# A change to a kernel

A Trainium2 kernel in raw Bass. Each change is traced through the code before it is run; then its result is given, and at the end why.

## The inputs

From the reference program:

~~~python
kernel_name = 'mk_prb_d2_jaxref_r8_09b2d6'
~~~

The reference program's inputs, by name, type and shape:

~~~text
L0_attn_x: float32 [8, 512, 128]
L0_attn_norm_w: float32 [128]
L0_attn_Wq: float32 [128, 128]
L0_attn_Wk: float32 [128, 128]
L0_attn_Wv: float32 [128, 128]
L0_attn_Wqf: float32 [8, 16]
L0_attn_Wkf: float32 [8, 16]
L0_attn_Wout: float32 [256, 128]
L0_ffn_w1_w: float32 [512, 128]
L0_ffn_w1_s: float32 [512]
L0_ffn_w2_w: float32 [512, 128]
L0_ffn_w2_s: float32 [512]
L0_ffn_h1_w: float32 [512, 512]
L0_ffn_h1_s: float32 [512]
L0_ffn_h2_w: float32 [512, 512]
L0_ffn_h2_s: float32 [512]
L0_ffn_w3_w: float32 [128, 512]
L0_ffn_w3_s: float32 [128]
L1_attn_Wq: float32 [128, 128]
L1_attn_bq: float32 [128]
L1_attn_Wk: float32 [128, 128]
L1_attn_bk: float32 [128]
L1_attn_Wv: float32 [128, 128]
L1_attn_bv: float32 [128]
L1_attn_Wo: float32 [128, 128]
L1_attn_bo: float32 [128]
L1_attn_ln_gamma: float32 [128]
L1_attn_ln_beta: float32 [128]
L1_ffn_Wg: float32 [8, 128]
L1_ffn_W1: float32 [8, 128, 512]
L1_ffn_b1: float32 [8, 512]
L1_ffn_W2: float32 [8, 512, 128]
L1_ffn_b2: float32 [8, 128]
~~~

## The kernel

This version passes the check below. Parts that the changes do not touch are left out, as marked.

~~~python
from contextlib import ExitStack
import math
import concourse.bass as bass
from concourse import mybir
F32 = mybir.dt.float32
F32R = mybir.dt.float32r
BF16 = mybir.dt.bfloat16
I32 = mybir.dt.int32
U32 = mybir.dt.uint32
ALU = mybir.AluOpType
ACT = mybir.ActivationFunctionType
AX_X = mybir.AxisListType.X
P = 128
NB, T = 8, 512
FIRST, LAST = 0, NB - 1
NT = T // P
H, D = 16, 8
G, HG = 4, 4
ROWS = 32
FC = 4
E = 8
WIN = 64
WQ = P + WIN
LIN, CAUSAL, SLIDE = range(3)
# ... lines 25 to 35 left out
SENT, PLACED = 3 * 16, HG * 16
SETUP_LOADS, FIRST_LOADS, GATE_LOADS, HIDDEN_LOADS, LATER_LOADS, EXPERT_LOADS = 5, 4, 6, 2, 17, 2
ROUTING = 6
K2 = 2
ROW = P + 2
STRIDE = NB * T + P
TILES = NB * T // P + E - 1
AFTER = E * STRIDE
REGION = AFTER + P * E
NOWHERE = 1 << 16
XB, OB, WB = 8, 4, 4
# ... lines 47 to 50 left out
GROUP = 10
PAIRS = G * GROUP
LIN_UNITS, CMAX_UNITS, CAUSAL_UNITS = tri_units("lin"), tri_units("cmax"), tri_units("causal")
SMAX_UNITS, SLIDE_UNITS = slide_units("smax"), slide_units("slide")
HALF = PAIRS // 2
# ... lines 56 to 64 left out
    return 8 if before else 0
def turned_by(d):
    return {AHEAD + HALF + 2: 0, AHEAD + PAIRS + 2: 1}.get(d)
# ... lines 68 to 73 stand in the diff
        n = a % PAIRS
        if a < PAIRS:
# ... lines 76 to 82 stand in the diff
            a += 1
        units += ["third_layer"] if d == third_at(before) else []
        units += [(SMAX_UNITS if kind == "smax" else CMAX_UNITS)[n]]
        units += ["prefix"] if d == 5 and before else []
# ... lines 87 to 93 left out
    units = []
# ... lines 95 to 106 left out
def dense_order(this, after):
    units = ["h1_0"] if after else []
# ... lines 109 to 115 left out
    units += ["h2_1"] if after else []
    units += ["h2_2"] if after else []
    units += ["hT2", "k2", "q2", "xnT2", "v2", "logits"] if this else []
# ... lines 119 to 125 stand in the diff
        return [CAUSAL_UNITS[n]] + ([f"rows{CAUSAL}_{CAUSAL_TURN[n]}"] if n in CAUSAL_TURN else [])
    for n in range(PAIRS):
# ... lines 128 to 136 stand in the diff
TIMES = {"opening": 1, "first": 1, "steady": NB - 2, "last": 1, "tail": 1}
BANKS = 7
def units_of(before, this, after):
# ... lines 140 to 143 left out
def places_of(units):
    at, done, place = 0, [0] * BANKS, {}
# ... lines 146 to 148 left out
        place[unit] = at % BANKS, done[at % BANKS]
# ... lines 150 to 172 left out
def build(nc, dram, out):
    with ExitStack() as ctx:
        def sb(name, shape, dt=F32, where=ctx):
            return where.enter_context(nc.sbuf_tensor(name, shape, dt))
        def pb(name, shape=(P, 512)):
# ... lines 178 to 191 left out
        earlier = sb("earlier_s", [P, E * E])
# ... lines 193 to 201 left out
        mrow_c, mrow_s = [sb(f"mrow_c{n}", [H * NT // 2, P], F32R) for n in range(2)], sb("mrow_s", [H * NT, P], F32R)
# ... lines 203 to 207 left out
        lg, lgs, ex, exs, gates, rank = (sb(n, [P, NT, E]) for n in ("lg", "lgs", "ex", "exs", "gates", "rank"))
        above, equal = (hrow[:, n:n + 2, :].rearrange("p a (b e) -> p (a b) e", e=E * E) for n in (0, 2))
        m1, gsum, rsum = (sb(n, [P, NT]) for n in ("m1", "gsum", "rsum"))
        gatesT = sb("gatesT_s", [P, T])
        picks, place = sb("picks", [P, NT + 1, K2 * E], BF16), sb("place", [P, NT, K2 * E])
# ... lines 213 to 219 stand in the diff
        with ExitStack() as early:
            Q1, QM, K1 = sb("Q1", [P, G, T], F32R, early), sb("QM", [P, G, T], F32R, early), sb("K1", [P, H, T], F32R, early)
# ... lines 222 to 229 left out
        late = h1T[:, :, :].rearrange("p c t -> p (c t)")
# ... lines 231 to 241 left out
        scratch = {n: nc.dram_tensor(f"slots_of_{n}", (H, ROWS, T), F32, kind="Internal").ap() for n in ("q1", "k1", "qm1", "q2", "k2")}
        sorted_rows = nc.dram_tensor("sorted_rows", (K2 * REGION, ROW), F32, kind="Internal").ap()
        counts = {
# ... lines 245 to 250 left out
            "sent_q1": SENT, "sent_k1": SENT, "sent_qm1": SENT, "sent_q2": SENT, "sent_k2": SENT,
            "slots_q1": 16, "slots_k1": PLACED, "slots_qm1": 16, "slots_q2": 16, "slots_k2": PLACED, "placed_c": 2 * PLACED, "placed_s": PLACED,
            "masked0": H // 2, "masked1": H // 2, "masked2": H // 2, "slide_edge": H // 2, "slide_middle": H // 2,
# ... lines 254 to 260 stand in the diff
            counts[f"tile_loaded{n}"] = 0
        for n in range(OB):
# ... lines 263 to 265 left out
        S = {name: ctx.enter_context(nc.semaphore(name)) for name in counts}
        def due(name, sequence, count):
            (b, ahead), each = sequence, counts[name]
            return b * each + (ahead * each + count)
        def in_bank(run, unit):
            part, b = run
# ... lines 272 to 277 left out
        def full_sem(run, unit):
            return S[f"full{PLACE[run[0]][unit][0]}"]
        def taken_sem(run, unit):
            return S[f"taken{PLACE[run[0]][unit][0]}"]
        def full_at(run, unit):
            return in_bank(run, unit) + 1
        def taken_at(run, unit):
            return in_bank(run, unit) + 1
        def bank_of(run, unit):
            return bank[PLACE[run[0]][unit][0]]
# ... lines 288 to 302 left out
        def _(sp):
# ... lines 304 to 325 left out
            for dst, src in later_loads:
                sp.dma_start(dst, src).then_inc(S["later_weights"], 16)
            sp.wait_ge(S["cleared"], 1)
            sp.dma_start(b2[0:E, :], dram["b2"]).then_inc(S["later_weights"], 16)
            assert len(later_loads) + 1 == LATER_LOADS
            def set_keys(name, cleared, parts, sem):
                sp.wait_ge(S[cleared], parts)
                for i in range(HG):
                    row = ROWS * i + 3 * D
                    sp.dma_start(slots_to[name][row:row + D, i:H:HG, :].bitcast(F32), scratch[name].rearrange("(g i) r t -> i r g t", i=HG)[i][3 * D:4 * D])\
                        .then_inc(S[sem], 16)
            def send(name, part, slots):
# ... lines 338 to 351 stand in the diff
                send(name, halves[0], (0, 2) if name in ("k1", "k2") else (0, 1))
                sp.wait_ge(taken_sem(run, name), taken_at(run, name))
                send(name, halves[1], (1,) if name in ("k1", "k2") else (2,))
            def fetch_sent(sequence, name):
                sp.wait_ge(S[f"sent_{name}"], due(f"sent_{name}", sequence, SENT))
                fetch(name)
            def place_max(run, unit, mrow, to, sem):
                sp.wait_ge(taken_sem(run, unit), taken_at(run, unit))
                n = mrow.shape[0] // HG
                for i in range(HG):
                    row = ROWS * i + 3 * D
                    sp.dma_start(to[row:row + 1, :, :].rearrange("p g (n t) -> p (g n) t", t=P).bitcast(F32),
                                 mrow[n * i:n * (i + 1), :].bitcast(F32)).then_inc(S[sem], 16)
# ... lines 365 to 367 left out
            def store(run, result_of):
                sp.wait_ge(taken_sem(run, "mixed_causal"), taken_at(run, "mixed_causal"))
                sp.dma_start(out_v[result_of], y[:, :, :]).then_inc(S["stored"], 16)
# ... lines 371 to 375 left out
            def body(run, before, this, after):
                part, b = run
# ... lines 378 to 388 left out
                if after:
                    if this:
                        sp.wait_ge(taken_sem(run, SLIDE_UNITS[-1]), taken_at(run, SLIDE_UNITS[-1]))
                    fetch_sent((b, 1), "k1")
                    fetch_sent((b, 1), "qm1")
                    fetch_sent((b, 1), "q1")
                if this:
# ... lines 396 to 406 stand in the diff
                sp.dma_start(W2[:, :, :, :].rearrange("p e c n -> p (e c) n"), dram["W2"].rearrange("e (c p) n -> p (e c) n", p=P))\
                    .then_inc(S["expert_weights"], 16)
            def load_tiles():
                sp.wait_ge(S["lists_ready"], 1)
                sp.wait_ge(S["rows_sent"], due("rows_sent", (LAST, 0), NT * K2 * 16))
# ... lines 412 to 417 stand in the diff
                    sp.dma_start(tile_rows[:, i % XB, :], sorted_rows[bass.ds(row, P), :]).then_inc(S[f"tile_loaded{i % XB}"], 16)
            set_keys("k1", "keys1_cleared", 2, "slots_set")
# ... lines 420 to 430 left out
            sp.wait_ge(S["stored"], 16 * NB)
            for n in range(OB):
                sp.wait_ge(S[f"tile_added{n}"], 16 * len(range(n, K2 * TILES, OB)))
        @block.tensor
        def _(pe):
# ... lines 436 to 467 left out
            def slide_max(run, n):
                h, parts = n // 2, []
                for j in (2 * (n % 2), 2 * (n % 2) + 1):
                    first = 0 if j == 0 else P * j - WIN
                    parts.append((WQ * (j % 2), q_part(Q1, h, P * j, P), K1[:, h, first:P * (j + 1)]))
                scores_into(run, SMAX_UNITS[n], parts)
            def causal_max(run, n):
                def part(h, j, at):
# ... lines 476 to 483 left out
            def tri_scores(run, units, keys, buf, n):
                def part(h, j, at):
# ... lines 486 to 526 left out
            def turn_causal_max(run, half):
                turn_max(run, f"causal_max{half}", mx_c[:, half, :], CMAX_UNITS[HALF * (half + 1) - 1])
# ... lines 529 to 555 left out
            def prefix(run, now):
# ... lines 557 to 564 left out
                mm.then_inc(full_sem(run, "prefix"), 1)
# ... lines 566 to 568 left out
            def pairs_stage(run, before):
                _, b = run
# ... lines 571 to 577 left out
                def beside_causal(n):
# ... lines 579 to 586 left out
                    if n == 21:
                        turn_attn(run, LIN)
                    if before and n in CAUSAL_WEIGH:
# ... lines 590 to 596 stand in the diff
                a = 0
                for d, (kind, n) in enumerate(maxima(before)):
                    while a < scores_by(before, d):
                        linear(a) if a < PAIRS else beside_causal(a - PAIRS)
# ... lines 601 to 607 left out
                    if (kind, n) == ("cmax", 0):
                        pe.wait_ge(S["slots_k2"], due("slots_k2", previous, PLACED))
                        pe.wait_ge(S["slots_q2"], due("slots_q2", previous, 16))
# ... lines 611 to 620 left out
            def slide_stage(run, before, this, after):
                _, b = run
# ... lines 623 to 662 left out
            def dense_stage(run, this, after):
                _, b = run
# ... lines 665 to 712 left out
                    project_rows(run, "logits", xnT, wgT[:, :], E)
                if after:
                    dense(run, "h2_3", h2T, hidden_b, 3)
# ... lines 716 to 723 stand in the diff
                    if n in CAUSAL_WEIGH:
                        weigh(previous, CAUSAL, CAUSAL_WEIGH[n], (SLIDE, previous))
                    if n in CAUSAL_TURN:
                        turn_heads(run, previous, CAUSAL, CAUSAL_TURN[n])
                for n in range(PAIRS):
# ... lines 729 to 742 stand in the diff
                turn_heads(run, previous, CAUSAL, 3)
                turn_attn(run, CAUSAL)
                mix_causal(run)
            def tile_turn(i):
                pe.wait_ge(S[f"tile_loaded{i % XB}"], 16 * (i // XB + 1))
                pe.transpose(tile_xT_bank(i), tile_rows[:, i % XB, 0:P], ident[:, :]).then_inc(S["tile_turned"], 1)
# ... lines 749 to 777 left out
            pe.wait_ge(S["setup_dve"], 1)
            pe.matmul(bank[BANKS - 2][:, P:2 * P], wqT, bdm, start=True, stop=True).then_inc(S["setup_pe"], 1)
# ... lines 780 to 791 stand in the diff
                pairs_stage(("steady", b), True)
                slide_stage(("steady", b), *PARTS["steady"])
                dense_stage(("steady", b), True, True)
            pairs_stage(("last", LAST), True)
# ... lines 796 to 798 left out
            for unit in UNITS["tail"][-BANKS:]:
                wait_taken(("tail", NB), unit)
            expert_tiles()
        @block.scalar
        def _(act):
            def evacuate(run, unit, to, func, scale=1.0, bias=0.0):
                act.wait_ge(full_sem(run, unit), full_at(run, unit))
# ... lines 806 to 820 left out
            def tri_unit(run, units, slot, n, func, scale, bias):
                half, u = n % 5 // 2, n % 5
# ... lines 823 to 832 left out
            def linear_stage(run, before):
                now = (run[1], 0)
                for n in range(PAIRS):
# ... lines 836 to 838 left out
                    slot = pair_slot(now, LIN, p) if n % 5 == 0 else slot_of(LIN, p)
# ... lines 840 to 845 left out
            def causal_stage(run, before):
                _, b = run
                now, previous = (b, 0), (b, -1)
                for n in range(PAIRS):
                    if before:
                        slot = pair_slot(previous, CAUSAL, n // 5, (LIN, now)) if n % 5 == 0 else slot_of(CAUSAL, n // 5)
# ... lines 852 to 856 left out
            def tail_stage(run):
                previous = (LAST, 0)
                for n in range(PAIRS):
                    slot = pair_slot(previous, CAUSAL, n // 5, (SLIDE, previous)) if n % 5 == 0 else slot_of(CAUSAL, n // 5)
                    tri_unit(run, CAUSAL_UNITS, slot, n, ACT.Exp, SCALE, 0.0)
            def slide_stage(run, before, this, after):
                _, b = run
                now, nxt, previous = (b, 0), (b, 1), (b, -1)
                other = (CAUSAL, previous) if before else (LIN, now)
                for n in range(len(SLIDE_UNITS)):
                    if this:
                        p, at = n // 4, NT * WQ * (n % 4 // 2) + 2 * WQ * (n % 2)
                        slot = pair_slot(now, SLIDE, p, other) if n % 4 == 0 else slot_of(SLIDE, p)
# ... lines 870 to 883 left out
            def dense_stage(run, this, after):
                part, b = run
# ... lines 886 to 910 left out
                    act.wait_ge(taken_sem(run, "q2"), taken_at(run, "q2"))
# ... lines 912 to 956 left out
        def _(pool):
# ... lines 958 to 968 left out
            def mask_slide(run, p):
                last_unit = SLIDE_UNITS[4 * p + 3]
                pool.wait_ge(taken_sem(run, last_unit), taken_at(run, last_unit))
                tiles = slot_of(SLIDE, p)[:, 0:2 * NT * WQ].rearrange("p (n c) -> p n c", c=WQ)
# ... lines 973 to 981 left out
            def add_input(sequence):
                pool.wait_ge(S["xn1"], due("xn1", sequence, 1))
                pool.tensor_tensor(xa[:, :, :], x_in[:, :, :], xn[:, :, :], ALU.add).then_inc(S["xa_ready"], 1)
            def fill_rows(now):
# ... lines 986 to 988 left out
                pool.tensor_copy(rows[:, :, :, 0:P], xn[:, :, :].unsqueeze(2).to_broadcast([P, NT, K2, P])).then_inc(S["rows_filled"], 1)
                pool.tensor_copy(rows[:, :, :, P + 1].bitcast(I32), token[:, :].unsqueeze(2).to_broadcast([P, NT, K2])).then_inc(S["rows_filled"], 1)
                pool.wait_ge(S["rows_filled"], due("rows_filled", now, 2))
                pool.tensor_scalar(token[:, :], token[:, :], float(T), None, ALU.add).then_inc(S["token_laps"], 1)
                pool.wait_ge(S["token_laps"], due("token_laps", now, 1))
            def send_row(now, n):
                if n == 0:
                    pool.wait_ge(S["gates_filled"], due("gates_filled", now, 1))
# ... lines 997 to 1005 stand in the diff
                if i == TILES:
                    for n in range(OB):
                        pool.wait_ge(S[f"tile_added{n}"], 16 * len(range(n, TILES, OB)))
                pool.wait_ge(S["tile_weighed"], i + 1)
                pool.indirect_dma_start(out=out.rearrange("b t d -> (b t) d"),
                                        out_offset=bass.IndirectOffsetOnAxis(ap=tile_rows[:, i % XB, P + 1:P + 2].bitcast(U32), axis=0),
                                        in_=tile_out[:, i % OB, :], in_offset=None, bounds_check=NB * T - 1, oob_is_err=False,
                                        compute_op=ALU.add).then_inc(S[f"tile_added{i % OB}"], 16)
            def body(run, before, this, after):
                _, b = run
# ... lines 1016 to 1036 left out
                pool.tensor_tensor(ex[:, :, :], euler[:, :, :], lgs[:, :, :], ALU.pow).then_inc(S["exped"], 1)
                fill_rows(now)
            def set_routing():
                pool.iota(counted[:, 0:NT], [[P, NT]], base=0, channel_multiplier=1).then_inc(S["routing_set"], 1)
# ... lines 1041 to 1047 stand in the diff
                pool.wait_ge(S["routing_set"], 3)
                pool.tensor_copy(base0[:, :], counted[:, 0:K2 * E])
                pool.tensor_copy(base[:, :], counted[:, 0:K2 * E]).then_inc(S["routing_set"], 1)
                pool.wait_ge(S["routing_set"], 4)
# ... lines 1052 to 1055 left out
                pool.memset(ones[:, :], 1.0).then_inc(S["routing_set"], 1)
                pool.wait_ge(S["routing_set"], 5)
                pool.affine_select(out=before_p[:, :], in_=ones[:, :], compare_op=ALU.is_gt, fill=0.0, base=0,
                                   pattern=[[1, P]], channel_multiplier=-1).then_inc(S["routing_set"], 1)
# ... lines 1060 to 1074 left out
            pool.memset(gatesT[:, :], 0.0).then_inc(S["cleared"], 1)
# ... lines 1076 to 1078 left out
            pool.tensor_tensor(w3T[:, :, :], w3T[:, :, :], s3.unsqueeze(1).to_broadcast([P, FC, P]), ALU.mult).then_inc(S["w3_scaled"], 1)
            send_after()
            pool.wait_ge(S["masks_ready"], 1)
            body(("first", FIRST), *PARTS["first"])
            for b in range(1, LAST):
                body(("steady", b), *PARTS["steady"])
# ... lines 1085 to 1095 stand in the diff
        def _(dve):
            def lap(name, sequence, n, ins):
                ins.then_inc(S[name], 1)
                dve.wait_ge(S[name], due(name, sequence, n))
# ... lines 1100 to 1121 left out
            def split_lo(run, sequence, name, bias=None):
                high, low = parts_of[name]
                dve.wait_ge(S[f"hi_{name}"], due(f"hi_{name}", sequence, 1))
                if bias is None:
                    ins = dve.tensor_tensor(low, bank_of(run, name)[:, :], high.bitcast(F32), ALU.subtract)
                else:
                    ins = dve.scalar_tensor_tensor(out=low, in0=bank_of(run, name)[:, :], scalar=bias, in1=high.bitcast(F32),
# ... lines 1129 to 1139 left out
            def slide_max(run, n):
                h = n // 2
                def part(j, at):
# ... lines 1143 to 1145 left out
            def causal_max(run, n):
                def part(h, j, at):
# ... lines 1148 to 1159 left out
            def negate_max(run, unit, mrow):
                dve.wait_ge(full_sem(run, unit), full_at(run, unit))
                dve.tensor_scalar(mrow[:, :], bank_of(run, unit)[0:mrow.shape[0], 0:P], -1.0, None, ALU.mult).then_inc(taken_sem(run, unit), 1)
# ... lines 1163 to 1182 left out
            def by_expert(x):
                return x.rearrange("p t (k e) -> p t k e", e=E)
            def shift_logits(run, now):
                dve.wait_ge(taken_sem(run, "logits"), taken_at(run, "logits"))
                lap("choice_laps", now, 1, dve.tensor_reduce(m1[:, :], lg[:, :, :], AX_X, ALU.max))
                dve.tensor_tensor(lgs[:, :, :], lg[:, :, :], m1[:, :].unsqueeze(2).to_broadcast([P, NT, E]), ALU.subtract).then_inc(S["shifted"], 1)
            def choose_experts(now):
# ... lines 1190 to 1192 left out
                lap("choice_laps", now, 2, dve.tensor_tensor(equal4, other, own, ALU.is_equal))
                lap("choice_laps", now, 3, dve.tensor_tensor(equal[:, :, :], equal[:, :, :], earlier[:, :].unsqueeze(1).to_broadcast([P, NT, E * E]), ALU.mult))
                lap("choice_laps", now, 4, dve.tensor_tensor(above[:, :, :], above[:, :, :], equal[:, :, :], ALU.add))
                lap("choice_laps", now, 5, dve.tensor_reduce(rank[:, :, :], above4, AX_X, ALU.add))
                for k in range(K2):
# ... lines 1198 to 1229 stand in the diff
                KE, KT, J = K2 * E, K2 * TILES, TILES - E + 2
                at = 0
                views = []
                for size in (KE, J, KT, KE * J, KE, K2 * E * E, KE, KE, KE, KT * E, KT, KT):
                    views.append(work[:, at:at + size])
                    at += size
                assert at <= WB * T
# ... lines 1237 to 1266 stand in the diff
                if i >= WB:
                    dve.wait_ge(S["tile_out_full"], i - WB + 1)
                e = dve.value_load(list_e[0:1, i:i + 1], min_val=0, max_val=E - 1)
                dve.tensor_copy(w_in[:, i % WB, :].unsqueeze(1), W1[:, bass.ds(e, 1), :])
                dve.tensor_copy(tile_b1[:, i % WB, :].unsqueeze(1), b1[:, :].rearrange("p (e c) -> p e c", c=FC)[:, bass.ds(e, 1), :])
                dve.tensor_copy(w_out[:, i % WB, :].unsqueeze(1), W2[:, :, :, :].rearrange("p e c n -> p e (c n)")[:, bass.ds(e, 1), :])\
                    .then_inc(S["tile_staged"], 1)
# ... lines 1274 to 1276 left out
            def add_mixed(run, sequence):
                dve.wait_ge(S["y_init"], due("y_init", sequence, 1))
                dve.wait_ge(full_sem(run, "mixed_causal"), full_at(run, "mixed_causal"))
                dve.tensor_tensor(y[:, :, :], bank_of(run, "mixed_causal")[:, :].rearrange("p (t n) -> p t n", n=P), y[:, :, :], ALU.add)\
                    .then_inc(taken_sem(run, "mixed_causal"), 1)
            def gate(run, c):
                dve.wait_ge(taken_sem(run, f"gate{c}"), taken_at(run, f"gate{c}"))
                dve.wait_ge(full_sem(run, f"up{c}"), full_at(run, f"up{c}"))
                dve.scalar_tensor_tensor(out=hidden_a[c], in0=bank_of(run, f"up{c}")[:, :], scalar=s2[:, c:c + 1],
                                         in1=hidden_a[c], op0=ALU.mult, op1=ALU.mult).then_inc(taken_sem(run, f"up{c}"), 1)
            def take_gates(run):
                take(run, "gatesT", gatesT[0:E, :], lambda x: x[0:E, :])
# ... lines 1289 to 1296 stand in the diff
                        divide_rows(run, now, LIN, LIN_TURN[a])
                    if a == PAIRS + 5:
                        divide_rows(run, now, LIN, 2)
                    if a == PAIRS + 15:
                        divide_rows(run, now, LIN, 3)
                    if a == PAIRS + 21:
# ... lines 1303 to 1309 stand in the diff
                a = 0
                for d, (kind, n) in enumerate(maxima(before)):
                    while a < scores_by(before, d):
                        beside_scores(a)
                        a += 1
                    if d == third_at(before):
                        dve.wait_ge(S["xa_ready"], due("xa_ready", now, 1))
                        dve.wait_ge(full_sem(run, "third_layer"), full_at(run, "third_layer"))
# ... lines 1318 to 1323 stand in the diff
                    if (kind, n) == ("cmax", 7):
                        take_gates(run)
                    if before and turned_by(d) is not None:
                        negate_max(run, f"causal_max{turned_by(d)}", mrow_c[turned_by(d)])
                while a < 2 * PAIRS:
                    beside_scores(a)
                    a += 1
            def slide_stage(run, before, this, after):
                _, b = run
# ... lines 1333 to 1364 left out
            def dense_stage(run, this, after):
                _, b = run
# ... lines 1367 to 1372 left out
                if this:
# ... lines 1374 to 1376 left out
                    dve.tensor_tensor(x1[:, :, :], bank_of(run, "mixed_first")[:, :].rearrange("p (t n) -> p t n", n=P), xs[:, :, :], ALU.add)\
                        .then_inc(taken_sem(run, "mixed_first"), 1)
                    dve.wait_ge(taken_sem(run, "mixed_first"), taken_at(run, "mixed_first"))
                    dve.sem_inc(S["x1_ready"], 1)
# ... lines 1381 to 1385 left out
                    dve.wait_ge(full_sem(run, "v2"), full_at(run, "v2"))
                    dve.tensor_tensor(V2[:, :, :, 0:D], bank_of(run, "v2")[:, :].rearrange("p (t h d) -> p t h d", t=NT, d=D),
                                      bv1[:, :].rearrange("p (h d) -> p h d", d=D).unsqueeze(1).to_broadcast([P, NT, H, D]), ALU.add)\
                        .then_inc(taken_sem(run, "v2"), 1)
                    take(run, "logits", lg[:, :, :], lambda x: x[:, 0:NT * E].rearrange("p (t e) -> p t e", e=E))
                    shift_logits(run, now)
# ... lines 1392 to 1398 stand in the diff
                def beside_scores(n):
                    if n in (18, 28, 38):
# ... lines 1401 to 1421 stand in the diff
                add_mixed(run, previous)
            first_stats((0, 0))
# ... lines 1424 to 1428 left out
            dve.tensor_tensor(bdm, bank[BANKS - 2][:, 0:P], blocks, ALU.mult).then_inc(S["setup_dve"], 1)
# ... lines 1430 to 1432 left out
            dve.memset(K1[:, 0:H // 2, :].bitcast(F32), 0.0).then_inc(S["keys1_cleared"], 1)
            slide_stage(("opening", -1), False, False, True)
            dense_stage(("opening", -1), False, True)
            dve.wait_ge(S["gate_weights"], 16 * GATE_LOADS)
            dve.wait_ge(S["cleared"], 1)
# ... lines 1438 to 1443 stand in the diff
            dense_stage(("first", FIRST), True, True)
            for b in range(1, LAST):
                pairs_stage(("steady", b), True, True)
                slide_stage(("steady", b), *PARTS["steady"])
                dense_stage(("steady", b), True, True)
            pairs_stage(("last", LAST), True, False)
            slide_stage(("last", LAST), *PARTS["last"])
# ... lines 1451 to 1457 stand in the diff
                take_xT(i)
def lay_out(i):
# ... lines 1460 to 1497 left out
~~~

## The check

Each version is built for the chip and then run in the instruction-level simulator with its race detector on. The run must end, and the outputs must be finite and agree with the reference within bounds. A version can fail by a data race, a semaphore race, a deadlock, NaN or inf, wrong values, a read of memory that it has not written, or a refusal by the build. The simulator fills memory that was never written with NaN and refuses most reads of bytes that still belong to an earlier tile.

## Change 1, to the kernel above

~~~diff
--- before.py
+++ after.py
@@ -68,6 +68,8 @@
 LIN_WEIGH, LIN_TURN = {16: 0, 26: 1, 36: 2}, {23: 0, 33: 1}
 CAUSAL_WEIGH, CAUSAL_TURN = {16: 0, 26: 1, 36: 2}, {23: 0, 33: 1}
 SLIDE_WEIGH, SLIDE_TURN = {12: 0, 20: 1, 30: 2}, {17: 0, 25: 1}
+def turned_at(before):
+    return 31 if before else 0
 def pairs_order(before):
     units, a = [], 0
     def score(a):
@@ -76,7 +78,7 @@
             return [LIN_UNITS[n]] + ([f"rows{LIN}_{LIN_TURN[n]}"] if n in LIN_TURN else [])
         return ([CAUSAL_UNITS[n]] if before else []) + ([f"rows{LIN}_2"] if n == 5 else []) + ([f"rows{LIN}_3"] if n == 15 else []) +\
             ([f"cols{LIN}"] if n == 21 else []) + ([f"rows{CAUSAL}_{CAUSAL_TURN[n]}"] if before and n in CAUSAL_TURN else []) +\
-            (["slide_max"] if n == 31 else [])
+            (["slide_max"] if n == turned_at(before) else [])
     for d, (kind, n) in enumerate(maxima(before)):
         while a < scores_by(before, d):
             units += score(a)
@@ -119,7 +121,8 @@
     units += ["h2_3"] if after else []
     return units
 def tail_scores_by(n):
-    return max(0, n - HALF - 9)
+    return max(0, n - HALF - 7)
+LISTED = {12: 0, 20: 1, 30: 2}
 def tail_order():
     units, a = ["prefix"], 0
     def score(n):
@@ -128,9 +131,10 @@
         while a < tail_scores_by(n):
             units += score(a)
             a += 1
-        units += [CMAX_UNITS[n]] + (["gatesT"] if n == 7 else []) + (["causal_max0"] if n == HALF + 2 else [])
+        units += [CMAX_UNITS[n]] + (["gatesT"] if n == 15 else []) + (["causal_max0"] if n == HALF else [])
+    units += ["causal_max1"]
     for a in range(a, PAIRS):
-        units += (["causal_max1"] if a == 12 else []) + score(a)
+        units += score(a)
     return units + [f"rows{CAUSAL}_2", f"rows{CAUSAL}_3", f"cols{CAUSAL}", "mixed_causal"]
 PARTS = {"opening": (False, False, True), "first": (False, True, True), "steady": (True, True, True), "last": (True, True, False),
          "tail": (True, False, False)}
@@ -213,7 +217,7 @@
         base, base0 = sb("base", [P, K2 * E]), sb("base0", [P, K2 * E])
         slot, slot_i = sb("slot", [P, NT * K2]), sb("slot_i", [P, NT * K2], U32)
         rows, pad_row = sb("rows", [P, NT, K2, ROW]), sb("pad_row", [P, ROW])
-        pad_i, lane = sb("pad_i", [P, K2 * E], U32), sb("lane", [P, 1])
+        pad_at = sb("pad_at", [P, K2 * E], I32)
         token, counted = sb("token", [P, NT]), sb("counted", [P, K2 * TILES], I32)
         before_p, ones = sb("before_p", [P, P], BF16), sb("ones", [P, P], BF16)
         list_e, list_r = sb("list_e", [P, K2 * TILES], I32), sb("list_r", [P, K2 * TILES], I32)
@@ -254,7 +258,7 @@
             "heads_out0": G, "heads_out1": G, "heads_out2": G, "heads_copied0": G, "heads_copied1": G, "heads_copied2": G,
             "x1_ready": 1, "shifted": 1, "exped": 1, "gated": 1, "picked": 1, "placed": 1, "rows_filled": 2, "gates_filled": 1,
             "token_laps": 1, "hidden_ready": 1, "third_added": 1, "rows_sent": NT * K2 * 16,
-            "routing_set": 0, "after_sent": 0, "pads_sent": 0, "pads_counted": 0, "list_laps": 0, "lists_ready": 0,
+            "late_k2": 0, "late_q2": 0, "routing_set": 0, "after_sent": 0, "pads_sent": 0, "pads_counted": 0, "list_laps": 0, "lists_ready": 0,
             "tile_staged": 0, "tile_turned": 0, "tile_xT_ready": 0, "tile_hidden_full": 0, "tile_gelu": 0, "tile_out_full": 0, "tile_weighed": 0,
         }
         for n in range(XB):
@@ -338,14 +342,15 @@
                 view = scratch[name].rearrange("h (s d) t -> s h d t", d=D)
                 for s in slots:
                     sp.dma_start(view[s], part.bitcast(F32)).then_inc(S[f"sent_{name}"], 16)
-            def fetch(name):
+            def fetch(name, groups=slice(0, G), sem="slots"):
                 to = slots_to[name]
                 if name in ("k1", "k2"):
-                    groups = scratch[name].rearrange("(g i) r t -> i r g t", i=HG)
+                    by_row = scratch[name].rearrange("(g i) r t -> i r g t", i=HG)
                     for i in range(HG):
-                        sp.dma_start(to[ROWS * i:ROWS * i + 3 * D, i:H:HG, :].bitcast(F32), groups[i][0:3 * D]).then_inc(S[f"slots_{name}"], 16)
+                        sp.dma_start(to[ROWS * i:ROWS * i + 3 * D, HG * groups.start + i:HG * groups.stop:HG, :].bitcast(F32), by_row[i][0:3 * D, groups])\
+                            .then_inc(S[f"{sem}_{name}"], 16)
                 else:
-                    sp.dma_start(to[:, :, :].bitcast(F32), scratch[name].rearrange("(g i) r t -> (i r) g t", i=HG)).then_inc(S[f"slots_{name}"], 16)
+                    sp.dma_start(to[:, groups, :].bitcast(F32), scratch[name].rearrange("(g i) r t -> (i r) g t", i=HG)[:, groups]).then_inc(S[f"{sem}_{name}"], 16)
             def split_and_send(run, sequence, name):
                 halves = parts_of[name]
                 sp.wait_ge(S[f"hi_{name}"], due(f"hi_{name}", sequence, 1))
@@ -396,11 +401,22 @@
                     split_and_send(run, (b, 0), "k2")
                     if before:
                         sp.wait_ge(S["heads_out1"], due("heads_out1", (b, -1), G))
-                    fetch_sent((b, 0), "k2")
-                    fetch_sent((b, 0), "q2")
+                    if after:
+                        fetch_sent((b, 0), "k2")
+                        fetch_sent((b, 0), "q2")
+                    else:
+                        for name in ("k2", "q2"):
+                            sp.wait_ge(S[f"sent_{name}"], due(f"sent_{name}", (b, 0), SENT))
+                        for half, sem in ((slice(0, G // 2), "slots"), (slice(G // 2, G), "late")):
+                            fetch("k2", half, sem)
+                            fetch("q2", half, sem)
             def tail():
+                sp.wait_ge(S["pads_counted"], 1)
+                sp.wait_ge(S["routing_set"], ROUTING)
+                for n in range(K2 * E):
+                    row = sp.value_load(pad_at[0:1, n:n + 1], min_val=0, max_val=K2 * REGION - P)
+                    sp.dma_start(sorted_rows[bass.ds(row, P), :], pad_row[:, :]).then_inc(S["pads_sent"], 16)
                 place_causal(("tail", NB))
-                store(("tail", NB), LAST)
             def load_experts():
                 sp.wait_ge(S["heads_out2"], due("heads_out2", (LAST, 0), G))
                 sp.dma_start(W1[:, :, :], dram["W1"].rearrange("e p n -> p e n")).then_inc(S["expert_weights"], 16)
@@ -412,6 +428,8 @@
                 sp.wait_ge(S["pads_sent"], 16 * K2 * E)
                 sp.wait_ge(S["after_sent"], 16 * K2 * E)
                 for i in range(K2 * TILES):
+                    if i == XB:
+                        store(("tail", NB), LAST)
                     if i >= XB:
                         sp.wait_ge(S[f"tile_added{(i - XB) % OB}"], 16 * ((i - XB) // OB + 1))
                     row = sp.value_load(list_r[0:1, i:i + 1], min_val=0, max_val=K2 * REGION - P)
@@ -590,7 +608,7 @@
                         weigh(previous, CAUSAL, CAUSAL_WEIGH[n], (LIN, now))
                     if before and n in CAUSAL_TURN:
                         turn_heads(run, previous, CAUSAL, CAUSAL_TURN[n])
-                    if n == 31:
+                    if n == turned_at(before):
                         turn_max(run, "slide_max", mx_s[:, :], SMAX_UNITS[-1])
                 pe.wait_ge(S["slots_k1"], due("slots_k1", now, PLACED))
                 pe.wait_ge(S["slots_qm1"], due("slots_qm1", now, 16))
@@ -716,8 +734,6 @@
             def tail_stage(run):
                 previous = (LAST, 0)
                 prefix(run, previous)
-                pe.wait_ge(S["slots_k2"], due("slots_k2", previous, PLACED))
-                pe.wait_ge(S["slots_q2"], due("slots_q2", previous, 16))
                 a = 0
                 def scores(n):
                     causal(run, previous, n)
@@ -729,14 +745,19 @@
                     while a < tail_scores_by(n):
                         scores(a)
                         a += 1
+                    if n == 0:
+                        pe.wait_ge(S["slots_k2"], due("slots_k2", previous, PLACED))
+                        pe.wait_ge(S["slots_q2"], due("slots_q2", previous, 16))
+                    if n == HALF:
+                        pe.wait_ge(S["late_k2"], PLACED)
+                        pe.wait_ge(S["late_q2"], 16)
                     causal_max(run, n)
-                    if n == 7:
+                    if n == 15:
                         turn_gates(run, previous)
-                    if n == HALF + 2:
+                    if n == HALF:
                         turn_causal_max(run, 0)
+                turn_causal_max(run, 1)
                 for a in range(a, PAIRS):
-                    if a == 12:
-                        turn_causal_max(run, 1)
                     scores(a)
                 turn_heads(run, previous, CAUSAL, 2)
                 weigh(previous, CAUSAL, 3)
@@ -780,12 +801,11 @@
             pe.wait_ge(S["first_weights"], 16 * FIRST_LOADS)
             slide_stage(("opening", -1), False, False, True)
             dense_stage(("opening", -1), False, True)
-            pe.wait_ge(S["masks_ready"], 1)
+            pe.wait_ge(S["slots_set"], 16 * (3 + HG))
+            pairs_stage(("first", FIRST), False)
             pe.wait_ge(S["routing_set"], ROUTING)
-            pe.wait_ge(S["slots_set"], 16 * (3 + HG))
             pe.wait_ge(S["slots2_set"], 16 * (2 + HG))
             pe.wait_ge(S["later_weights"], 16 * LATER_LOADS)
-            pairs_stage(("first", FIRST), False)
             slide_stage(("first", FIRST), *PARTS["first"])
             dense_stage(("first", FIRST), True, True)
             for b in range(1, LAST):
@@ -997,9 +1017,6 @@
                     pool.wait_ge(S["placed"], due("placed", now, 1))
                 pool.indirect_dma_start(out=sorted_rows, out_offset=bass.IndirectOffsetOnAxis(ap=slot_i[:, n:n + 1], axis=0),
                                         in_=rows[:, n // K2, n % K2, :], in_offset=None).then_inc(S["rows_sent"], 16)
-            def send_pad(n):
-                pool.indirect_dma_start(out=sorted_rows, out_offset=bass.IndirectOffsetOnAxis(ap=pad_i[:, n:n + 1], axis=0),
-                                        in_=pad_row[:, :], in_offset=None).then_inc(S["pads_sent"], 16)
             def add_tile(i):
                 if i == 0:
                     pool.wait_ge(S["stored"], 16 * NB)
@@ -1041,7 +1058,6 @@
                 pool.wait_ge(S["routing_set"], 1)
                 pool.tensor_copy(token[:, :], counted[:, 0:NT]).then_inc(S["routing_set"], 1)
                 pool.wait_ge(S["routing_set"], 2)
-                pool.tensor_copy(lane[:, :], token[:, 0:1])
                 for k in range(K2):
                     last = pool.iota(counted[:, E * k:E * (k + 1)], [[STRIDE, E]], base=REGION * k, channel_multiplier=0)
                 last.then_inc(S["routing_set"], 1)
@@ -1085,11 +1101,8 @@
             body(("last", LAST), *PARTS["last"])
             for n in range(NT * K2):
                 send_row((LAST, 0), n)
-            pool.wait_ge(S["pads_counted"], 1)
             for p in range(H // 2):
                 mask_tri(("tail", NB), (LAST, 0), CAUSAL, CAUSAL_UNITS, p)
-                for n in range(K2):
-                    send_pad(K2 * p + n)
             for i in range(K2 * TILES):
                 add_tile(i)
         @block.vector
@@ -1198,32 +1211,31 @@
                     last = dve.tensor_scalar(picks[:, 0:NT, E * k:E * (k + 1)], rank[:, :, :], float(k), None, ALU.is_equal)
                 last.then_inc(S["picked"], 1)
                 dve.wait_ge(S["picked"], due("picked", now, 1))
+            def place_rows(run, now):
+                wide = by_expert(place[:, :, :])
+                dve.wait_ge(full_sem(run, "prefix"), full_at(run, "prefix"))
+                prefix = bank_of(run, "prefix")[:, 0:(NT + 1) * K2 * E].rearrange("p (t n) -> p t n", t=NT + 1)
+                lap("choice_laps", now, 6, dve.tensor_tensor(place[:, :, :], prefix[:, 0:NT, :], base[:, :].unsqueeze(1).to_broadcast([P, NT, K2 * E]), ALU.add))
+                dve.tensor_tensor(base[:, :], prefix[:, NT, :], base[:, :], ALU.add).then_inc(taken_sem(run, "prefix"), 1)
+                lap("choice_laps", now, 7, dve.tensor_tensor(place[:, :, :], place[:, :, :], picks[:, 0:NT, :], ALU.mult))
+                dve.wait_ge(S["rows_filled"], due("rows_filled", now, 2))
+                lap("choice_laps", now, 8, dve.tensor_reduce(slot[:, :].rearrange("p (t k) -> p t k", k=K2), wide, AX_X, ALU.add))
+                lap("choice_laps", now, 9, dve.tensor_copy(slot_i[:, :], slot[:, :]))
+                dve.sem_inc(S["placed"], 1)
             def weigh_experts(now):
                 wide, flat = by_expert(place[:, :, :]), by_expert(picks[:, 0:NT, :])
                 dve.wait_ge(S["exped"], due("exped", now, 1))
-                lap("choice_laps", now, 6, dve.scalar_tensor_tensor(out=exs[:, :, :], in0=rank[:, :, :], scalar=1.5, in1=ex[:, :, :], op0=ALU.is_lt, op1=ALU.mult))
-                lap("choice_laps", now, 7, dve.tensor_reduce(gsum[:, :], exs[:, :, :], AX_X, ALU.add))
-                lap("choice_laps", now, 8, dve.reciprocal(rsum[:, :], gsum[:, :]))
+                lap("choice_laps", now, 10, dve.scalar_tensor_tensor(out=exs[:, :, :], in0=rank[:, :, :], scalar=1.5, in1=ex[:, :, :], op0=ALU.is_lt, op1=ALU.mult))
+                lap("choice_laps", now, 11, dve.tensor_reduce(gsum[:, :], exs[:, :, :], AX_X, ALU.add))
+                lap("choice_laps", now, 12, dve.reciprocal(rsum[:, :], gsum[:, :]))
                 dve.tensor_tensor(gates[:, :, :], exs[:, :, :], rsum[:, :].unsqueeze(2).to_broadcast([P, NT, E]), ALU.mult).then_inc(S["gated"], 1)
                 dve.wait_ge(S["gated"], due("gated", now, 1))
-                lap("choice_laps", now, 9, dve.tensor_tensor(wide, flat, gates[:, :, :].unsqueeze(2).to_broadcast([P, NT, K2, E]), ALU.mult))
-                dve.wait_ge(S["rows_filled"], due("rows_filled", now, 2))
+                lap("choice_laps", now, 13, dve.tensor_tensor(wide, flat, gates[:, :, :].unsqueeze(2).to_broadcast([P, NT, K2, E]), ALU.mult))
                 dve.tensor_reduce(rows[:, :, :, P], wide, AX_X, ALU.add).then_inc(S["gates_filled"], 1)
-            def place_rows(run, now):
-                wide = by_expert(place[:, :, :])
-                dve.wait_ge(S["gates_filled"], due("gates_filled", now, 1))
-                dve.wait_ge(full_sem(run, "prefix"), full_at(run, "prefix"))
-                prefix = bank_of(run, "prefix")[:, 0:(NT + 1) * K2 * E].rearrange("p (t n) -> p t n", t=NT + 1)
-                lap("choice_laps", now, 10, dve.tensor_tensor(place[:, :, :], prefix[:, 0:NT, :], base[:, :].unsqueeze(1).to_broadcast([P, NT, K2 * E]), ALU.add))
-                dve.tensor_tensor(base[:, :], prefix[:, NT, :], base[:, :], ALU.add).then_inc(taken_sem(run, "prefix"), 1)
-                lap("choice_laps", now, 11, dve.tensor_tensor(place[:, :, :], place[:, :, :], picks[:, 0:NT, :], ALU.mult))
-                lap("choice_laps", now, 12, dve.tensor_reduce(slot[:, :].rearrange("p (t k) -> p t k", k=K2), wide, AX_X, ALU.add))
-                lap("choice_laps", now, 13, dve.tensor_copy(slot_i[:, :], slot[:, :]))
-                dve.sem_inc(S["placed"], 1)
             def count_pads(run):
                 dve.wait_ge(taken_sem(run, "prefix"), taken_at(run, "prefix"))
-                dve.tensor_scalar(pad_i[:, :], base[:, :], lane[:, 0:1], None, ALU.add).then_inc(S["pads_counted"], 1)
-            def list_tiles():
+                dve.tensor_copy(pad_at[:, :], base[:, :]).then_inc(S["pads_counted"], 1)
+            def list_tiles(part):
                 def lap_list(n, ins):
                     ins.then_inc(S["list_laps"], 1)
                     dve.wait_ge(S["list_laps"], n)
@@ -1237,30 +1249,33 @@
                 n_rows, steps, tile_no, more, tiles, befores, starts, ends, jumps, done, expert, row = views
                 def by_k(x):
                     return x.rearrange("p (k e) -> p k e", k=K2)
-                dve.tensor_copy(tile_no, counted[:, :])
-                lap_list(1, dve.tensor_tensor(n_rows, base[:, :], base0[:, :], ALU.subtract))
-                lap_list(2, dve.tensor_scalar(steps, tile_no[:, 0:J], float(P), None, ALU.mult))
-                lap_list(3, dve.tensor_tensor(more.rearrange("p (n j) -> p n j", j=J), n_rows.unsqueeze(2).to_broadcast([P, KE, J]),
-                                              steps.unsqueeze(1).to_broadcast([P, KE, J]), ALU.is_gt))
-                lap_list(4, dve.tensor_reduce(tiles, more.rearrange("p (n j) -> p n j", j=J), AX_X, ALU.add))
                 four = befores.rearrange("p (k e j) -> p k e j", k=K2, j=E)
-                lap_list(5, dve.tensor_tensor(four, by_k(tiles).unsqueeze(2).to_broadcast([P, K2, E, E]),
-                                              earlier[:, :].rearrange("p (e j) -> p e j", j=E).unsqueeze(1).to_broadcast([P, K2, E, E]), ALU.mult))
-                lap_list(6, dve.tensor_reduce(by_k(starts), four, AX_X, ALU.add))
-                dve.tensor_tensor(ends, starts, tiles, ALU.add)
-                lap_list(7, dve.tensor_scalar(jumps, tiles, -float(P), float(STRIDE), ALU.mult, ALU.add))
                 past = done.rearrange("p (k i e) -> p k i e", k=K2, e=E)
-                lap_list(8, dve.tensor_tensor(past, tile_no[:, 0:TILES].unsqueeze(1).unsqueeze(3).to_broadcast([P, K2, TILES, E]),
-                                              by_k(ends).unsqueeze(2).to_broadcast([P, K2, TILES, E]), ALU.is_ge))
-                lap_list(9, dve.tensor_reduce(by_k(expert), past, AX_X, ALU.add))
-                lap_list(10, dve.tensor_scalar(expert, expert, float(E - 1), None, ALU.min))
-                dve.tensor_copy(list_e[:, :], expert)
-                lap_list(11, dve.tensor_tensor(past, past, by_k(jumps).unsqueeze(2).to_broadcast([P, K2, TILES, E]), ALU.mult))
-                lap_list(12, dve.tensor_reduce(by_k(row), past, AX_X, ALU.add))
-                lap_list(13, dve.scalar_tensor_tensor(out=row, in0=tile_no, scalar=float(P), in1=row, op0=ALU.mult, op1=ALU.add))
-                lap_list(14, dve.tensor_scalar(row[:, TILES:KT], row[:, TILES:KT], float(REGION - P * TILES), None, ALU.add))
-                lap_list(15, dve.tensor_copy(list_r[:, :], row))
-                dve.sem_inc(S["lists_ready"], 1)
+                if part == 0:
+                    dve.tensor_copy(tile_no, counted[:, :])
+                    lap_list(1, dve.tensor_tensor(n_rows, base[:, :], base0[:, :], ALU.subtract))
+                    lap_list(2, dve.tensor_scalar(steps, tile_no[:, 0:J], float(P), None, ALU.mult))
+                    lap_list(3, dve.tensor_tensor(more.rearrange("p (n j) -> p n j", j=J), n_rows.unsqueeze(2).to_broadcast([P, KE, J]),
+                                                  steps.unsqueeze(1).to_broadcast([P, KE, J]), ALU.is_gt))
+                    lap_list(4, dve.tensor_reduce(tiles, more.rearrange("p (n j) -> p n j", j=J), AX_X, ALU.add))
+                if part == 1:
+                    lap_list(5, dve.tensor_tensor(four, by_k(tiles).unsqueeze(2).to_broadcast([P, K2, E, E]),
+                                                  earlier[:, :].rearrange("p (e j) -> p e j", j=E).unsqueeze(1).to_broadcast([P, K2, E, E]), ALU.mult))
+                    lap_list(6, dve.tensor_reduce(by_k(starts), four, AX_X, ALU.add))
+                    dve.tensor_tensor(ends, starts, tiles, ALU.add)
+                    lap_list(7, dve.tensor_scalar(jumps, tiles, -float(P), float(STRIDE), ALU.mult, ALU.add))
+                    lap_list(8, dve.tensor_tensor(past, tile_no[:, 0:TILES].unsqueeze(1).unsqueeze(3).to_broadcast([P, K2, TILES, E]),
+                                                  by_k(ends).unsqueeze(2).to_broadcast([P, K2, TILES, E]), ALU.is_ge))
+                    lap_list(9, dve.tensor_reduce(by_k(expert), past, AX_X, ALU.add))
+                if part == 2:
+                    lap_list(10, dve.tensor_scalar(expert, expert, float(E - 1), None, ALU.min))
+                    dve.tensor_copy(list_e[:, :], expert)
+                    lap_list(11, dve.tensor_tensor(past, past, by_k(jumps).unsqueeze(2).to_broadcast([P, K2, TILES, E]), ALU.mult))
+                    lap_list(12, dve.tensor_reduce(by_k(row), past, AX_X, ALU.add))
+                    lap_list(13, dve.scalar_tensor_tensor(out=row, in0=tile_no, scalar=float(P), in1=row, op0=ALU.mult, op1=ALU.add))
+                    lap_list(14, dve.tensor_scalar(row[:, TILES:KT], row[:, TILES:KT], float(REGION - P * TILES), None, ALU.add))
+                    lap_list(15, dve.tensor_copy(list_r[:, :], row))
+                    dve.sem_inc(S["lists_ready"], 1)
             def stage_tile(i):
                 if i == 0:
                     dve.wait_ge(S["expert_weights"], 16 * EXPERT_LOADS)
@@ -1289,8 +1304,6 @@
             def pairs_stage(run, before, after):
                 _, b = run
                 now, previous = (b, 0), (b, -1)
-                if before:
-                    weigh_experts(previous)
                 def beside_scores(a):
                     n = a % PAIRS
                     if a in LIN_TURN:
@@ -1303,7 +1316,7 @@
                         take(run, f"cols{LIN}", attnT[:, LIN, :])
                     if a >= PAIRS and n in CAUSAL_TURN and before:
                         divide_rows(run, previous, CAUSAL, CAUSAL_TURN[n])
-                    if a == PAIRS + 31:
+                    if a == PAIRS + turned_at(before):
                         negate_max(run, "slide_max", mrow_s)
                         if after:
                             first_stats((b, 1))
@@ -1318,6 +1331,8 @@
                         dve.sem_inc(S["third_added"], 1)
                         dve.tensor_tensor(xs[:, :, :], bank_of(run, "third_layer")[:, :].rearrange("p (t n) -> p t n", n=P), xa[:, :, :], ALU.add)\
                             .then_inc(taken_sem(run, "third_layer"), 1)
+                        if before:
+                            weigh_experts(previous)
                     slide_max(run, n) if kind == "smax" else causal_max(run, n)
                     if d == 5 and before:
                         place_rows(run, previous)
@@ -1392,7 +1407,6 @@
                     choose_experts(now)
             def tail_stage(run):
                 previous = (LAST, 0)
-                weigh_experts(previous)
                 place_rows(run, previous)
                 count_pads(run)
                 a = 0
@@ -1401,21 +1415,25 @@
                         copy_heads(previous, CAUSAL, n // 10 - 1)
                     if n in CAUSAL_TURN:
                         divide_rows(run, previous, CAUSAL, CAUSAL_TURN[n])
+                    if n in LISTED:
+                        list_tiles(LISTED[n])
                 for n in range(PAIRS):
                     while a < tail_scores_by(n):
                         beside_scores(a)
                         a += 1
                     causal_max(run, n)
-                    if n == 7:
+                    if n == 9:
+                        weigh_experts(previous)
+                    if n == 15:
                         take_gates(run)
-                    if n == HALF + 2:
+                    if n == HALF:
                         negate_max(run, "causal_max0", mrow_c[0])
+                negate_max(run, "causal_max1", mrow_c[1])
                 for a in range(a, PAIRS):
-                    if a == 12:
-                        negate_max(run, "causal_max1", mrow_c[1])
-                        list_tiles()
                     beside_scores(a)
                 divide_rows(run, previous, CAUSAL, 2)
+                for i in range(2):
+                    stage_tile(i)
                 copy_heads(previous, CAUSAL, 3)
                 divide_rows(run, previous, CAUSAL, 3)
                 take(run, f"cols{CAUSAL}", attnT[:, CAUSAL, :])
@@ -1438,6 +1456,7 @@
             dve.tensor_copy(causal_neg[:, T - P:T], causal_f)
             dve.tensor_scalar(slide_top[:, :], slide_f[:, WIN:P], -1.0, HUGE, ALU.is_ge, ALU.mult)
             dve.tensor_copy(slide_neg[:, :], slide_f).then_inc(S["masks_ready"], 1)
+            dve.wait_ge(S["masks_ready"], 1)
             dve.wait_ge(S["later_weights"], 16 * LATER_LOADS)
             pairs_stage(("first", FIRST), False, True)
             slide_stage(("first", FIRST), *PARTS["first"])
@@ -1451,7 +1470,6 @@
             dense_stage(("last", LAST), True, False)
             tail_stage(("tail", NB))
             for i in range(2):
-                stage_tile(i)
                 take_xT(i)
             for i in range(2, K2 * TILES):
                 stage_tile(i)
~~~

### Trace

1. Inventory, in diff order.
 - `turned_at`: slide_max unit at n=31, or n=0 when nothing precedes.
 - Tail order: scores from `n - HALF - 7`, gatesT at 15, causal_max0 at 20, causal_max1 after the maxima; `LISTED`.
 - `pad_i`/`lane` become `pad_at` I32.
 - Semaphores `late_k2`, `late_q2`.
 - `fetch` by groups; the last block fetches in halves.
 - SP tail sends the pads; the last `store` moves into `load_tiles` at i=8.
 - PE: turn positions, slot waits, startup waits.
 - Pool: `send_pad` and `lane` removed.
 - DVE: `place_rows` before `weigh_experts`, laps renumbered; `list_tiles` in three parts; two `stage_tile` calls earlier; own wait on `masks_ready`.

2. `fetch` geometry. For k2, half 0, i=1: destination heads `1:8:4` = 1, 5; source `by_row[1][0:24, 0:2]` is g=0,1, heads 4g+1 = 1, 5. Half 1: `9:16:4` = 9, 13, g=2,3. Shapes are (24, 2, T) on both sides. The default `slice(0, G)` gives `i:16:4`, the old view. For q2, `[:, groups]` selects the g axis on both sides. Every byte is covered once.

3. Counts. Half 0 adds 4·16 = 64 to `slots_k2` and 16 to `slots_q2`, equal to one block's share. Half 1 adds 64 to `late_k2` and 16 to `late_q2`; PE waits for `PLACED` = 64 and 16. Each wait asks for the full total, so no partial set of engine increments can meet it.

4. Does PE read half 1 too early? `causal_max` 0..19 covers pairs 0..3 at five units per pair, heads 0..7, groups 0 and 1. The late waits stand before `causal_max(20)`. Scores a=0 start when n-27 > 0, at n=28, after both waits.

5. Could the placement of the maxima collide with the q2 fetch, which also writes rows 24..31? Placement waits for `taken` of causal_max0, whose PE turn is issued after the wait on `late_q2`. That transfer has landed by then.

6. Tail unit order across engines. Units: prefix, CMAX0..15, gatesT, CMAX16..20, causal_max0, CMAX21..39 with scores 0..11 mixed in (n=39 gives 12), causal_max1, scores 12..39 with two `rows` units among them, then the last two `rows` units, `cols` and `mixed_causal`. PE and DVE use the same n==15, n==HALF and after-loop points, both after `causal_max(n)`. causal_max1 needs CMAX39 taken, which DVE does first. The orders agree.

7. Gate values in the tail: DVE runs `weigh_experts` after CMAX9 and PE turns gates after CMAX15. Pool's row sends need `placed` and gates, both early; its masks follow. DVE waits for no mask before those points, so no cycle appears.

8. Laps: choose 1..5, place 6..9, weigh 10..13. In a steady block place is at d=5 and weigh at d=`third_at(True)`=8; in the tail place precedes n=9. Program order matches the numbers. `place` is reduced at lap 8 before weigh rewrites it at lap 13.

9. Removed waits in this pair. `rows_filled` now stands in `place_rows` before slot_i is written, and weigh, which writes `rows[..., P]`, comes later on DVE, so it is still covered. The wait on `gates_filled` in `place_rows` protected `place` against the old reduce; in the new order the next `place_rows` comes a block later, past many DVE waits on later DVE completions.

10. Is there a cycle through `xa_ready`? DVE waits for it at d=8 before `weigh_experts(previous)`. Should Pool send the previous rows, which need gates_filled, before `add_input(now)`, both would stop. Pool's body lines are left out; `add_input` needs only `xn1`. This stays open, without printed evidence of a fault. For gatesT at (cmax,7), `turned_by` puts causal_max0 at AHEAD+22, implying cmax n at about AHEAD+n, after d=8 unless AHEAD is below 1.

11. slide_max at a=40 in the first block: it must follow the last SMAX unit. `scores_by(False, d)` is left out. `pairs_order`, PE and DVE all use `turned_at`. DVE takes it before `first_stats`.

12. Startup waits. PE drops `masks_ready` and delays `routing_set` and `later_weights`. `prefix`, which uses `before_p`, does not run in the first pairs stage, and the ROUTING wait precedes everything after. DVE keeps `later_weights` and gains `masks_ready`. Pool waits for `masks_ready` before masking, and weighing uses masked tiles. Weights of third_layer: Pool scales `w3T` under `w3_scaled`; PE's wait lines are left out. `slots_set` still precedes the stage.

13. Pads. `pad_at` is a DVE copy of `base` after prefix was taken, then `pads_counted`; SP waits for it and for `routing_set` 6. Values are whole numbers below 2·REGION = 2·(33792+1024) = 69632, exact in fp32. The highest start of the second list is 34816+7·4224+4096 = 68480, below 69632-128. Each transfer writes 128 rows past the final count, inside STRIDE = 4096+128. 16 transfers give 256, which `load_tiles` awaits. Last-block row sends may be in flight from Pool, but their slots lie below the final `base`: no shared row. All operands are SBUF or DRAM, legal for SP.

14. List parts. a=12, 20, 30 all fall after the score loop, laps 1..15 in order. `four` and `past` are views defined on every call; `work`'s backing is not printed. `stage_tile(0)` and `(1)` run after a=39, when the lists are complete, and wait for `expert_weights`. SP's `load_experts` waits for `heads_out2` of the last block, already needed, and nothing after `mixed_causal`.

15. Store. SP loads tiles 0..7, then at i=8 waits for mixed_causal and stores, then waits for `tile_added0`. Pool's `add_tile(0)` waits for `stored` 16·NB, which this store completes. DVE's path to `add_mixed` does not need tile 8. No cycle. Tile loads may now overlap the end of attention; where `tile_rows` lies is left out. Four staging buffers cover i=0,1 without reuse.

16. Weighing: no printed line shows a failure. The riskiest new access is the SP pad write beside Pool's last row sends, closed by `pad_at` copying the final `base` after the prefix was taken; the half fetch closes by the `late_*` waits. Unseen Pool order and aliasing leave some doubt, deadlock or race in that order. The forecast is a pass.

Verdict before the run: it passes the check (chance of passing: 70 in 100).

### Result

The version passed the check. It also gave the right result on a Trainium2 chip.

## Why change 1 passed

A near version failed with a data race:

~~~text
RaceCondition: Single-core race (core 0)
READ(slide_neg_s) without proper synchronization with prior op WRITE(slide_neg_s) which is DVE instruction #36, but this READ is only synchronized with DVE instructions through #33.
Prior Instruction I-15742 : DVE TensorCopy out=[dt.bfloat16@slide_neg_s_set:[[192, 128], [1, 192]]] in=[dt.float32@x1_set+128:[[512, 128], [1, 192]]]  update:S[masks_ready]++1
[cut]
~~~

From that version to this one:

~~~diff
--- before.py
+++ after.py
@@ -1457,4 +1457,5 @@
             dve.tensor_scalar(slide_top[:, :], slide_f[:, WIN:P], -1.0, HUGE, ALU.is_ge, ALU.mult)
             dve.tensor_copy(slide_neg[:, :], slide_f).then_inc(S["masks_ready"], 1)
+            dve.wait_ge(S["masks_ready"], 1)
             dve.wait_ge(S["later_weights"], 16 * LATER_LOADS)
             pairs_stage(("first", FIRST), False, True)
~~~

The easiest break is the startup order of `slide_neg`. DVE writes it with `dve.tensor_copy(slide_neg[:, :], slide_f).then_inc(S["masks_ready"], 1)`. In the kernel before the change, PE ran `pe.wait_ge(S["masks_ready"], 1)` before its first pairs stage. A DVE wait on a bank PE filled there therefore also implied that the copy had finished. The change removes that PE wait, so PE's signals no longer carry that order.

The near version's message names `WRITE(slide_neg_s)` as DVE instruction #36, and says the read is synchronized with DVE only through #33. The reading instruction is cut from the message. It is likely DVE's own `slide_max`, because the only differing line, `dve.wait_ge(S["masks_ready"], 1)`, stands on DVE's stream before `pairs_stage(("first", FIRST), False, True)`. The copy is the one that raises the semaphore, so once the wait passes its write is complete.

The deciding rule is in the Trainium skill's VectorE page: the DRAIN between two DVE instructions does not make a same-engine read after a write safe, and a semaphore does. The message, too, reports a read after a write as not synchronized.

The delayed `routing_set` and `later_weights` waits on PE still precede `slide_stage(("first", FIRST), ...)`. The second halves of k2 and q2 are ordered by the `late_k2` and `late_q2` waits before `causal_max` 20. How the near version behaves on a chip is not run.

The trace in hindsight. No step decided the real risk. Step 12 noted that PE "drops `masks_ready`" and DVE "gains `masks_ready`", but never said that the first had carried the order for DVE's own read and that the second replaces it. The nearest misjudgement is in step 16, "The riskiest new access is the SP pad write": the near version's run puts the fragile place at `slide_neg`. No count is false: 64 and 16 for the late fetches, 256 for the pads, 69632 and 68480 for the row bounds, and score 0 at n=28 all recount. Steps 10, 11, 14 and 15 left Pool's order, `scores_by`, the backing of `work` and the place of `tile_rows` open; the pass settles those for the simulator, and the chip run gave the right result.

To carry over. When a change removes one engine's wait on a semaphore, check whether the writing engine's own later reads had relied on that wait through the other engine's signals, since DVE program order alone does not order a read after a write.
